# A change to a kernel

A Trainium2 kernel in raw Bass. Each change is traced through the code before it is run; then its result is given, and at the end why.

## The inputs

From the reference program:

~~~python
kernel_name = 'mk_conv_preact_d1_conv_nhwc512_r2_c3d0ce'
_drawn_inputs = setup_inputs
def setup_inputs(seed: int=0):
    np.random.seed(seed)
    _w = jnp.asarray
    def _rec_inputs():
        import jax
        import jax.numpy as jnp
        _gk = jax.random.key(seed)
        x = -0.0003957 + 1 * jax.random.normal(jax.random.fold_in(_gk, 1), (8, 56, 56, 256), jnp.float32)
        return x
    x = _rec_inputs()
    def _L0_conv_setup():
        import jax, jax.numpy as jnp
        import numpy as np
        DIM = 256
        HEADS = 8
        HEAD_DIM = DIM // HEADS
        N_WIN = 7
        TOPK = 4
        SCALE = DIM ** (-0.5)
        def _grid2seq(t, rs):
            B, C, H, W = t.shape
            rh, rw = (H // rs[0], W // rs[1])
            t = t.reshape(B, HEADS, HEAD_DIM, rh, rs[0], rw, rs[1])
            t = t.transpose(0, 1, 3, 5, 4, 6, 2)
            return (t.reshape(B, HEADS, rh * rw, rs[0] * rs[1], HEAD_DIM), rh, rw)
        def _seq2grid(t, rh, rw, rs):
            B, m, nreg, _, d = t.shape
            t = t.reshape(B, m, rh, rw, rs[0], rs[1], d)
            t = t.transpose(0, 1, 6, 2, 4, 3, 5)
            return t.reshape(B, m * d, rh * rs[0], rw * rs[1])
        key = jax.random.key(seed)
        ks = jax.random.split(key, 7)
        B, H, W = (8, 56, 56)
        x = jax.random.normal(ks[0], (B, H, W, DIM), dtype=jnp.float32)
        qkv_w = jax.random.normal(ks[1], (3 * DIM, DIM), dtype=jnp.float32) * DIM ** (-0.5)
        qkv_b = jnp.zeros((3 * DIM,), dtype=jnp.float32)
        lepe_w = jax.random.normal(ks[2], (DIM, 1, 3, 3), dtype=jnp.float32) * 0.1
        lepe_b = jnp.zeros((DIM,), dtype=jnp.float32)
        out_w = jax.random.normal(ks[3], (DIM, DIM), dtype=jnp.float32) * DIM ** (-0.5)
        out_b = jnp.zeros((DIM,), dtype=jnp.float32)
        return {'x': x, 'qkv_w': qkv_w, 'qkv_b': qkv_b, 'lepe_w': lepe_w, 'lepe_b': lepe_b, 'out_w': out_w, 'out_b': out_b}
    _L0_conv_all = _L0_conv_setup()
    _L0_conv_in = {k: v for k, v in _L0_conv_all.items() if k in ('qkv_w', 'qkv_b', 'lepe_w', 'lepe_b', 'out_w', 'out_b')}
    del _L0_conv_all
    return {'x': x, 'L0_conv_qkv_w': _L0_conv_in['qkv_w'], 'L0_conv_qkv_b': _L0_conv_in['qkv_b'], 'L0_conv_lepe_w': _L0_conv_in['lepe_w'], 'L0_conv_lepe_b': _L0_conv_in['lepe_b'], 'L0_conv_out_w': _L0_conv_in['out_w'], 'L0_conv_out_b': _L0_conv_in['out_b']}
def setup_inputs(seed=0):
    import zlib
    import numpy as np
    out = dict(_drawn_inputs(seed))
    spreads = {'L0_conv_qkv_b': (0.0, 0.1), 'L0_conv_lepe_b': (0.0, 0.1), 'L0_conv_out_b': (0.0, 0.1)}
    factors = {}
    for name, (base, spread) in spreads.items():
        noise = np.random.default_rng([zlib.crc32(name.encode()), seed]).standard_normal(out[name].shape)
        drawn = base * np.exp(spread * noise) if base else spread * noise
        out[name] = jnp.asarray(drawn.astype(out[name].dtype))
    for name, factor in factors.items():
        out[name] = (out[name] * factor).astype(out[name].dtype)
    return out
~~~

## The kernel

This version passes the check below. Lines that stand in the diff are not repeated here, as marked.

~~~python
from contextlib import ExitStack
import concourse.bass as bass
# ... lines 3 to 8 stand in the diff
P = 128
NB, H, W, C = 8, 56, 56, 256
HEADS, HD = 8, 32
NWIN, TOPK = 7, 4
RS = H // NWIN
RT = RS * RS
NREG = NWIN * NWIN
ROW = RS * W
TOK = H * W
KC = C // P
HG = P // HD
PAIRS = HEADS // 2
KEYS = TOPK * RT
CH = KEYS // P
TT = 2 * W
NT = ROW // TT
PADW = W + 2
GROUP = C // 32
# ... lines 27 to 32 stand in the diff
    x_img = x.rearrange("(b r) (j p) c -> b p (r j) c", b=NB, p=TT)
    with ExitStack() as ctx:
        def sb(name, shape, dt=F32):
            return ctx.enter_context(nc.sbuf_tensor(name, shape, dt))
        def sem(name):
            return ctx.enter_context(nc.semaphore(name))
        wqkv = sb("wqkv", [P, KC, 3 * C])
        wout = sb("wout", [P, KC, C])
        bqkv = sb("bqkv", [P, 3 * KC])
        bq_scaled = sb("bq_scaled", [P, KC])
        bout = sb("bout", [TT, C])
        taps = sb("taps", [P, KC, TAPS])
        btap = sb("btap", [P, KC])
        ident = sb("ident", [P, P])
        group = sb("group", [P, P])
        x_tok = sb("x_tok", [P, NWIN * NT * C])
        x_in = x_tok[0:TT, :].rearrange("p (t c) -> p t c", c=C)
        v_pad = x_tok[:, 0:KC * PADW * PADW].rearrange("p (k r c) -> p k r c", k=KC, r=PADW)
        xn = sb("xn", [P, KC, TOK])
        k_all = sb("k_all", [P, KC, TOK])
        v_tok = sb("v_tok", [RT, NREG, C])
        lepe = sb("lepe", [P, KC, TOK])
        q_blocks = sb("q_blocks", [P, KC, NWIN, HG, RT])
        o_row = sb("o_row", [P, KC, ROW])
        resid = sb("resid", [TT, NT, C])
        o_stage = sb("o_stage", [TT, NT, C])
        probs = sb("probs", [P, PAIRS, KEYS])
        v_row = probs[:, :, :].rearrange("p a b -> p (a b)")[:, 0:KC * ROW].rearrange("p (k t) -> p k t", k=KC)
        probs_t = sb("probs_t", [P, CH, HEADS * RT])
        k_sel = sb("k_sel", [P, 2, KC, KEYS])
        v_sel = sb("v_sel", [P, 2, CH, C])
        neg_max = sb("neg_max", [P, PAIRS])
        denom = sb("denom", [P, PAIRS])
        rdenom = sb("rdenom", [P, PAIRS])
        stats = sb("stats", [P, KC, NWIN, 6])
        mv = sb("mv", [P, KC, 2])
        dev = sb("dev", [P, KC])
        var2 = sb("var2", [P, KC])
        rstd = sb("rstd", [P, KC])
        neg_half = sb("neg_half", [P, KC])
        shift = sb("shift", [P, KC])
        x_sum = sb("x_sum", [P, KC, NREG])
        qk_mean = sb("qk_mean", [P, 2 * KC, NREG])
# ... lines 76 to 84 stand in the diff
        setup_done, zeros_done = sem("setup_done"), sem("zeros_done")
        x_turned, x_evac, stats_done, mean_done, mean_taken, var_done = map(
            sem, ("x_turned", "x_evac", "stats_done", "mean_done", "mean_taken", "var_done"))
        var_ready, scale_ready, row_normed, region_sums = map(sem, ("var_ready", "scale_ready", "row_normed", "region_sums"))
        var_eps, rstd_ready = sem("var_eps"), sem("rstd_ready")
        v_proj, k_proj, v_evac, k_evac, v_turned, v_tok_evac, pad_clear, pad_evac = map(
            sem, ("v_proj", "k_proj", "v_evac", "k_evac", "v_turned", "v_tok_evac", "pad_clear", "pad_evac"))
        means_proj, means_evac, affinity_done, top_done, lepe_done = map(
            sem, ("means_proj", "means_evac", "affinity_done", "top_done", "lepe_done"))
        q_proj, q_evac_act, q_evac_dve = sem("q_proj"), sem("q_evac_act"), sem("q_evac_dve")
        k_sel_done, scores_done, max_done, exp_done, probs_done = map(
            sem, ("k_sel_done", "scores_done", "max_done", "exp_done", "probs_done"))
        probs_turned, probs_t_evac, attn_done, o_row_done, out_proj, out_evac, resid_ready = map(
            sem, ("probs_turned", "probs_t_evac", "attn_done", "o_row_done", "out_proj", "out_evac", "resid_ready"))
        def by_region(flat):
            return flat.rearrange("p (g r c) -> p r g c", g=NWIN, r=RS)
        def by_image(flat):
            return flat.rearrange("p (r g c) -> p r g c", r=RS, g=NWIN)
        def q_block(s, k, h):
# ... lines 104 to 110 stand in the diff
        block = ctx.enter_context(nc.Block())
        @block.sync
        def _(sp):
            sp.dma_start(x_in, x_img[0]).then_inc(x_in_done, 16)
            sp.dma_start(ident[:], ident_d).then_inc(weights_in, 16)
            sp.dma_start(group[:], group_d).then_inc(weights_in, 16)
            sp.dma_start(wqkv[:], w_qkv.rearrange("(k p) o -> p k o", p=P)).then_inc(weights_in, 16)
            sp.dma_start(bqkv[:], b_qkv).then_inc(weights_in, 16)
            sp.dma_start(taps[:], w_tap).then_inc(weights_in, 16)
# ... lines 120 to 147 stand in the diff
                    sp.dma_start(x_in, x_img[b + 1]).then_inc(x_in_done, 16)
                with sp.Fori(1, NWIN) as rr:
                    store_row(b * NWIN + rr - 1)
                    regions(b, rr)
                store_row(b * NWIN + NWIN - 1)
# ... lines 153 to 159 stand in the diff
            pool.memset(q_blocks[:, :, :, :, :], 0.0).then_inc(zeros_done, 1)
            def add_bias(g):
                pool.wait_ge(resid_in, 16 * (g + 1))
                pool.tensor_tensor(resid[:], resid[:], bout[:, :].unsqueeze(1).to_broadcast([TT, NT, C]),
                                   ALU.add).then_inc(resid_ready, 1)
            def regions(b, rr):
# ... lines 166 to 180 stand in the diff
                pool.wait_ge(var_eps, b + 1)
                pool.tensor_tensor(rstd[:], var2[:], neg_half[:], ALU.pow).then_inc(rstd_ready, 1)
                wait_alone(pool, x_turned, KC * NWIN * (b + 1))
# ... lines 184 to 230 stand in the diff
                        n = KC * t + k
                        act.wait_ge(x_turned, KC * NWIN * b + n + 1)
                        act.copy(xn[:, k, ROW * t:ROW * (t + 1)], bank[n % 4][:, 0:ROW]).then_inc(x_evac, 1)
                act.wait_ge(scale_ready, b + 1)
                with act.Fori(0, NWIN) as rr:
                    g = b * NWIN + rr
# ... lines 237 to 244 stand in the diff
                                       bias=bqkv[:, 2 * KC + k:2 * KC + k + 1]).then_inc(v_evac, 1)
                    for k in range(KC):
                        act.wait_ge(k_proj, KC * g + k + 1)
# ... lines 248 to 254 stand in the diff
                act.wait_ge(means_proj, b + 1)
# ... lines 256 to 263 stand in the diff
            def settle(ins, base):
                own[0] += 1
                ins.then_inc(dve_self, 1)
                wait_alone(dve, dve_self, base + own[0])
            dve.wait_ge(weights_in, 16 * N_WEIGHTS)
# ... lines 269 to 276 stand in the diff
                for t in range(TAPS):
                    for k in range(KC):
                        src = v_pad[:, k, bass.ds(rr * RS + t // 3, RS), t % 3:t % 3 + W]
                        if t == 0:
                            ins = dve.tensor_scalar(o[k], src, taps[:, k, 0:1], btap[:, k:k + 1], ALU.mult, ALU.add)
                        else:
                            dve.wait_ge(dve_self, base + KC * (t - 1) + k + 1)
                            ins = dve.scalar_tensor_tensor(o[k], src, taps[:, k, t:t + 1], o[k], ALU.mult, ALU.add)
                        if t < TAPS - 1:
                            ins.then_inc(dve_self, 1)
                        elif k == KC - 1:
                            ins.then_inc(lepe_done, 1)
            def sums_row(b, rr):
                dve.wait_ge(row_normed, KC * (b * NWIN + rr + 1))
                for k in range(KC):
                    ins = dve.tensor_reduce(
# ... lines 293 to 351 stand in the diff
                own[0] = 0
                base = b * PER_IMAGE
                for k in range(KC):
                    last = dve.bn_aggr(mv[:, k, :], stats[:, k, :, :])
                last.then_inc(mean_done, 1)
                dve.wait_ge(mean_taken, b + 1)
                settle(dve.tensor_tensor(dev[:], mv[:, :, 0], bank[4][:, 0:KC], ALU.subtract), base)
                settle(dve.tensor_tensor(dev[:], dev[:], dev[:], ALU.mult), base)
                dve.tensor_tensor(var2[:], dev[:], mv[:, :, 1], ALU.add).then_inc(var_done, 1)
                dve.wait_ge(var_ready, b + 1)
                dve.tensor_scalar(var2[:], bank[5][:, 0:KC], EPS, None, ALU.add).then_inc(var_eps, 1)
                dve.wait_ge(rstd_ready, b + 1)
                dve.scalar_tensor_tensor(shift[:], bank[4][:, 0:KC], -1.0, rstd[:], ALU.mult,
                                         ALU.mult).then_inc(scale_ready, 1)
                sums_row(b, 0)
# ... lines 367 to 384 stand in the diff
            pe.wait_ge(zeros_done, 2)
            def project(dst, col, rr, done):
                for k in range(KC):
# ... lines 388 to 454 stand in the diff
                        last.then_inc(x_turned, 1)
                pe.wait_ge(mean_done, b + 1)
                pe.matmul(bank[4][:, 0:KC], group[:], mv[:, :, 0], start=True, stop=True).then_inc(mean_taken, 1)
# ... lines 458 to 475 stand in the diff
                            last = pe.transpose(bank[4 + reg // 2][0:RT, at:at + P],
                                                v_row[:, k, RT * reg:RT * (reg + 1)], ident[:])
# ... lines 478 to 499 stand in the diff
    from concourse.bass_utils import run_bass_kernel_spmd as run
    def chunked(a):
        a = np.asarray(a)
        return np.ascontiguousarray(np.moveaxis(a.reshape(-1, P, *a.shape[1:]), 0, 1))
    arrays = {
        "x": np.ascontiguousarray(np.asarray(x).reshape(NB * NWIN, ROW, C)),
        "w_qkv": np.ascontiguousarray(np.asarray(L0_conv_qkv_w).T),
        "w_out": np.ascontiguousarray(np.asarray(L0_conv_out_w).T),
        "b_qkv": chunked(L0_conv_qkv_b),
        "b_out": np.ascontiguousarray(np.broadcast_to(np.asarray(L0_conv_out_b), (TT, C))),
        "w_tap": chunked(np.asarray(L0_conv_lepe_w).reshape(C, TAPS)),
        "b_tap": chunked(L0_conv_lepe_b),
        "ident": np.eye(P, dtype=np.float32),
        "group": np.kron(np.eye(P // GROUP), np.full((GROUP, GROUP), 1.0 / GROUP)).astype(np.float32),
    }
    nc = bacc.Bacc("TRN2", target_bir_lowering=False, num_devices=1)
    args = [nc.dram_tensor(f"{n}_dram", list(a.shape), F32, kind="ExternalInput").ap() for n, a in arrays.items()]
    out = nc.dram_tensor("out_dram", [NB * NWIN, ROW, C], F32, kind="ExternalOutput").ap()
    attention_kernel(nc, *args, out)
    r = run(nc, [{f"{n}_dram": a for n, a in arrays.items()}], core_ids=[0])
    return r.results[0]["out_dram"].reshape(NB, H, W, C)
~~~

## The check

Each version is built for the chip and then run in the instruction-level simulator with its race detector on. The run must end, and the outputs must be finite and agree with the reference within bounds. A version can fail by a data race, a semaphore race, a deadlock, NaN or inf, wrong values, a read of memory that it has not written, or a refusal by the build. The simulator fills memory that was never written with NaN and refuses most reads of bytes that still belong to an earlier tile. The race detector takes semaphore waits and drains, with what follows from them, as order. Queue order serves between TensorE's matmuls and transposes, except in the row-tile case below; on another engine it does not order a compute instruction's write after an earlier compute instruction's read, whatever the distance. It also counts as data races, when nothing orders them, two engines on one PSUM bank and 32-partition quadrant, reads included; two matmuls from different row tiles of one tiling mode into one bank and quadrant; and two Pool instructions in which different Q7 cores both read or both write the same 16 partitions, the cores being counted from each operand's start partition. A wait on an engine's compute instruction covers its earlier compute instructions. Most reads of SBUF or PSUM bytes last written under another tensor's name are refused, padding included.

## Change 1, to the kernel above

~~~diff
--- before.py
+++ after.py
@@ -3,6 +3,7 @@
 from concourse import mybir
 F32 = mybir.dt.float32
 U32 = mybir.dt.uint32
+I32 = mybir.dt.int32
 ALU = mybir.AluOpType
 ACT = mybir.ActivationFunctionType
 AX = mybir.AxisListType
@@ -27,6 +28,10 @@
 EPS = 1e-5
 SCALE = C ** -0.5
 TAPS = 9
+IDX_BITS = 6
+BY_DMA = (0, 1, 3)
+BY_POOL = 2
+START = 1
 def attention_kernel(nc, x, w_qkv, w_out, b_qkv, b_out, w_tap, b_tap, ident_d, group_d, out):
     x_rows = x.rearrange("g (j p) c -> g p j c", p=TT)
     out_rows = out.rearrange("g (j p) c -> g p j c", p=TT)
@@ -76,9 +81,11 @@
         affinity = sb("affinity", [NREG, NREG])
         top = sb("top", [NREG, 8])
         top_idx = sb("top_idx", [NREG, 8], U32)
-        idx_row = sb("idx_row", [1, NREG * TOPK], U32)
+        packed_idx = sb("packed_idx", [NREG, TOPK], I32)
+        idx_row = sb("idx_row", [1, NREG], I32)
         bank = [ctx.enter_context(nc.psum_tensor(f"bank{i}", [P, 512], F32)) for i in range(8)]
         weights_in, x_in_done, idx_in = sem("weights_in"), sem("x_in_done"), sem("idx_in")
+        v_sel_done = sem("v_sel_done")
         v_sel_in = [sem("v_sel_in0"), sem("v_sel_in1")]
         resid_in, out_stored = sem("resid_in"), sem("out_stored")
         dve_self = sem("dve_self")
@@ -104,7 +111,13 @@
             return q_blocks[s, k, :, h, :].rearrange("p g (r c) -> p r g c", r=RS)
         def slot_uses(g, rc):
             return g * (4 if rc % 2 == 0 else 3) + rc // 2 + 1
+        q_bank = [bank[7], bank[3]]
         N_WEIGHTS = 8
+        def chosen(eng, rr, rc):
+            word = eng.value_load(idx_row[0:1, bass.ds(rr * NWIN + rc, 1)])
+            return [nc.s_assert_within((word >> (IDX_BITS * j)) & (2 ** IDX_BITS - 1), 0, NREG - 1,
+                                       skip_runtime_bounds_check_because="max_index gives one of the 49 regions")
+                    for j in range(TOPK)]
         def wait_alone(eng, semaphore, value):
             eng.wait_ge(semaphore, value)
             eng.wait_ge(weights_in, 16 * N_WEIGHTS)
@@ -120,28 +133,28 @@
             sp.dma_start(btap[:], b_tap).then_inc(weights_in, 16)
             sp.dma_start(wout[:], w_out.rearrange("(k p) o -> p k o", p=P)).then_inc(weights_in, 16)
             sp.dma_start(bout[:], b_out).then_inc(weights_in, 16)
+            sp.sem_inc(out_stored, START)
             def store_row(g):
-                sp.wait_ge(out_evac, 2 * g + 2)
+                sp.wait_ge(out_evac, START + 2 * g + 2)
                 sp.dma_start(out_rows[g], o_stage[:]).then_inc(out_stored, 16)
             def regions(b, rr):
                 g = b * NWIN + rr
                 for rc in range(NWIN):
                     r = g * NWIN + rc
-                    wait_alone(sp, attn_done, r - 1 if rc else r)
-                    for j in range(TOPK):
-                        reg = sp.value_load(idx_row[0:1, bass.ds((rr * NWIN + rc) * TOPK + j, 1)],
-                                            min_val=0, max_val=NREG - 1)
+                    reg = chosen(sp, rr, rc)
+                    wait_alone(sp, attn_done, START + (r - 1 if rc else r))
+                    for j in BY_DMA:
                         half = RT * (j % 2)
                         sp.dma_start(v_sel[half:half + RT, rc % 2, j // 2, :],
-                                     v_tok[:, bass.ds(reg, 1), :]).then_inc(v_sel_in[rc % 2], 16)
+                                     v_tok[:, bass.ds(reg[j], 1), :]).then_inc(v_sel_in[rc % 2], 16)
                     if rc == 2:
-                        sp.wait_ge(out_evac, 2 * g)
+                        sp.wait_ge(out_evac, START + 2 * g)
                         sp.dma_start(resid[:], x_rows[g]).then_inc(resid_in, 16)
             def image(b, last):
                 sp.wait_ge(top_done, b + 1)
-                sp.dma_start(idx_row[:], top_idx[:, 0:TOPK]).then_inc(idx_in, 16)
+                sp.dma_start(idx_row[:], packed_idx[:, 0:1]).then_inc(idx_in, 16)
                 wait_alone(sp, idx_in, 16 * (b + 1))
-                wait_alone(sp, v_tok_evac, 4 * NWIN * (b + 1))
+                wait_alone(sp, v_tok_evac, START + 4 * NWIN * (b + 1))
                 regions(b, 0)
                 if not last:
                     sp.wait_ge(lepe_done, NWIN * (b + 1))
@@ -153,7 +166,7 @@
             with sp.Fori(0, NB - 1) as b:
                 image(b, False)
             image(NB - 1, True)
-            sp.wait_ge(out_stored, 16 * NB * NWIN)
+            sp.wait_ge(out_stored, START + 16 * NB * NWIN)
         @block.gpsimd
         def _(pool):
             pool.memset(neg_half[:], -0.5).then_inc(zeros_done, 1)
@@ -166,15 +179,19 @@
                 g = b * NWIN + rr
                 for rc in range(NWIN):
                     r = g * NWIN + rc
-                    pool.wait_ge(scores_done, PAIRS * (r - 1) if rc else PAIRS * r)
+                    reg = chosen(pool, rr, rc)
+                    pool.wait_ge(scores_done, START + PAIRS * (r - 1 if rc else r))
                     for j in range(TOPK):
-                        reg = pool.value_load(idx_row[0:1, bass.ds((rr * NWIN + rc) * TOPK + j, 1)],
-                                              min_val=0, max_val=NREG - 1)
                         last = pool.tensor_copy(k_sel[:, rc % 2, :, RT * j:RT * (j + 1)],
-                                                k_all[:, :, bass.ds(reg * RT, RT)])
+                                                k_all[:, :, bass.ds(reg[j] * RT, RT)])
                     last.then_inc(k_sel_done, 1)
+                    pool.wait_ge(attn_done, START + (r - 1 if rc else r))
+                    pool.tensor_copy(v_sel[0:RT, rc % 2, 1, :],
+                                     v_tok[:, bass.ds(reg[BY_POOL], 1), :].rearrange("p n c -> p (n c)")
+                                     ).then_inc(v_sel_done, 1)
                     if rc == 4:
                         add_bias(g)
+            pool.sem_inc(pad_evac, START)
             pool.wait_ge(weights_in, 16 * N_WEIGHTS)
             with pool.Fori(0, NB) as b:
                 pool.wait_ge(zeros_done, 2)
@@ -184,47 +201,56 @@
                 pool.memset(v_pad[:, :, 0:PADW:PADW - 1, :], 0.0).then_inc(pad_clear, 1)
                 pool.memset(v_pad[:, :, 1:PADW - 1, 0:PADW:PADW - 1], 0.0).then_inc(pad_clear, 1)
                 with pool.Fori(0, NWIN) as rr:
-                    pool.wait_ge(v_evac, KC * (b * NWIN + rr + 1))
+                    pool.wait_ge(v_evac, START + KC * (b * NWIN + rr + 1))
                     for k in range(KC):
                         last = pool.tensor_copy(
                             v_pad[:, k, bass.ds(rr * RS + 1, RS), 1:1 + W].rearrange("p r (g c) -> p r g c", g=NWIN),
                             by_region(v_row[:, k, :]))
                     last.then_inc(pad_evac, 1)
                 pool.wait_ge(idx_in, 16 * (b + 1))
-                wait_alone(pool, k_evac, KC * NWIN * (b + 1))
+                wait_alone(pool, k_evac, START + KC * NWIN * (b + 1))
                 with pool.Fori(0, NWIN) as rr:
                     regions(b, rr)
         @block.scalar
         def _(act):
             act.wait_ge(weights_in, 16 * N_WEIGHTS)
             act.wait_ge(setup_done, 1)
-            def q_blocks_evac(g):
-                act.wait_ge(q_proj, 2 * g + 1)
-                for h in range(HG):
+            for s in (x_evac, v_evac, k_evac, v_tok_evac, probs_t_evac):
+                act.sem_inc(s, START)
+            def q_evac(g, k, heads):
+                act.wait_ge(q_proj, KC * g + k + 1)
+                for h in heads:
                     s = slice(HD * h, HD * (h + 1))
-                    last = act.activation(q_block(s, 0, h), by_image(bank[0][s, 0:ROW]), ACT.Identity,
-                                          bias=bq_scaled[s, 0:1], scale=SCALE)
+                    last = act.activation(q_block(s, k, h), by_image(q_bank[k][s, 0:ROW]), ACT.Identity,
+                                          bias=bq_scaled[s, k:k + 1], scale=SCALE)
                 last.then_inc(q_evac_act, 1)
-            def probs_t_out(r):
-                for c in range(CH):
-                    act.wait_ge(probs_turned, CH * r + c + 1)
-                    if c == 0:
-                        act.wait_ge(attn_done, r)
-                    act.copy(probs_t[:, c, :], bank[4 + c][:, :]).then_inc(probs_t_evac, 1)
-            def exps(r):
+            def probs_t_out(r, k):
+                act.wait_ge(probs_turned, KC * r + k + 1)
+                if k == 0:
+                    act.wait_ge(attn_done, START + r)
+                act.copy(probs_t[:, k, :], bank[4 + k][:, :]).then_inc(probs_t_evac, 1)
+            def exp(r, p):
+                act.wait_ge(max_done, PAIRS * r + p + 1)
+                act.activation(probs[:, p, :], bank[p][:, 0:KEYS], ACT.Exp, bias=neg_max[:, p:p + 1],
+                               accum_out=denom[:, p:p + 1]).then_inc(exp_done, 1)
+            def regions(b, rr, last):
+                g = b * NWIN + rr
                 for p in range(PAIRS):
-                    act.wait_ge(max_done, PAIRS * r + p + 1)
-                    if p == 0:
-                        act.wait_ge(probs_turned, CH * r)
-                    act.activation(probs[:, p, :], bank[p][:, 0:KEYS], ACT.Exp, bias=neg_max[:, p:p + 1],
-                                   accum_out=denom[:, p:p + 1]).then_inc(exp_done, 1)
-            def regions(b, rr):
-                g = b * NWIN + rr
-                q_blocks_evac(g)
-                for rc in range(NWIN):
+                    exp(g * NWIN, p)
+                for rc in range(NWIN - 1):
                     r = g * NWIN + rc
-                    exps(r)
-                    probs_t_out(r)
+                    exp(r + 1, 0)
+                    exp(r + 1, 1)
+                    probs_t_out(r, 0)
+                    exp(r + 1, 2)
+                    probs_t_out(r, 1)
+                    exp(r + 1, 3)
+                if not last:
+                    q_evac(g + 1, 0, range(HG))
+                for k in range(KC):
+                    probs_t_out(g * NWIN + NWIN - 1, k)
+                if not last:
+                    q_evac(g + 1, 1, range(HG // 2))
             with act.Fori(0, NB) as b:
                 for t in range(NWIN):
                     for k in range(KC):
@@ -237,8 +263,8 @@
                     for k in range(KC):
                         act.activation(xn[:, k, bass.ds(rr * ROW, ROW)], xn[:, k, bass.ds(rr * ROW, ROW)], ACT.Identity,
                                        bias=shift[:, k:k + 1], scale=rstd[:, k:k + 1]).then_inc(row_normed, 1)
-                    act.wait_ge(v_turned, 4 * g)
-                    act.wait_ge(pad_evac, g)
+                    act.wait_ge(v_turned, START + 4 * g)
+                    act.wait_ge(pad_evac, START + g)
                     for k in range(KC):
                         act.wait_ge(v_proj, KC * g + k + 1)
                         act.activation(by_region(v_row[:, k, :]), by_image(bank[2 + k][:, 0:ROW]), ACT.Identity,
@@ -248,7 +274,7 @@
                         act.activation(by_region(k_all[:, k, bass.ds(rr * ROW, ROW)]), by_image(bank[k][:, 0:ROW]),
                                        ACT.Identity, bias=bqkv[:, KC + k:KC + k + 1]).then_inc(k_evac, 1)
                     for m in range(4):
-                        act.wait_ge(v_turned, 4 * g + m + 1)
+                        act.wait_ge(v_turned, START + 4 * g + m + 1)
                         n = min(2, NWIN - 2 * m)
                         act.copy(v_tok[:, bass.ds(rr * NWIN + 2 * m, n), :],
                                  bank[4 + m][0:RT, 0:n * C].rearrange("p (n c) -> p n c", n=n)).then_inc(v_tok_evac, 1)
@@ -256,8 +282,11 @@
                 for m in range(2 * KC):
                     act.activation(qk_mean[:, m, :], bank[0][:, NREG * m:NREG * (m + 1)], ACT.Identity,
                                    bias=bqkv[:, m:m + 1], scale=1.0 / RT).then_inc(means_evac, 1)
-                with act.Fori(0, NWIN) as rr:
-                    regions(b, rr)
+                q_evac(b * NWIN, 0, range(HG))
+                q_evac(b * NWIN, 1, range(HG // 2))
+                with act.Fori(0, NWIN - 1) as rr:
+                    regions(b, rr, False)
+                regions(b, NWIN - 1, True)
         @block.vector
         def _(dve):
             own = [0]
@@ -269,8 +298,9 @@
             dve.tensor_scalar(bq_scaled[:], bqkv[:, 0:KC], SCALE, None, ALU.mult).then_inc(setup_done, 1)
             PER_REGION = PAIRS
             SELF_A2 = 2
-            SELF_TOP = 2
+            SELF_TOP = 5
             LEPE_ROW = KC * (TAPS - 1)
+            IN_B = SELF_A2 + SELF_TOP + NWIN * LEPE_ROW
             PER_IMAGE = SELF_A2 + SELF_TOP + NWIN * LEPE_ROW + NREG * PER_REGION
             def lepe_row(base, rr):
                 o = [lepe[:, k, bass.ds(rr * ROW, ROW)].rearrange("p (r c) -> p r c", c=W) for k in range(KC)]
@@ -293,59 +323,72 @@
                         x_sum[:, k, bass.ds(rr * NWIN, NWIN)],
                         xn[:, k, bass.ds(rr * ROW, ROW)].rearrange("p (r g c) -> p g r c", r=RS, g=NWIN), AX.XY, ALU.add)
                 ins.then_inc(region_sums, 1)
-            def q_blocks_evac(g):
-                dve.wait_ge(q_proj, 2 * g + 2)
-                for h in range(HG):
+            for s in (out_evac, o_row_done):
+                dve.sem_inc(s, START)
+            def q_evac(g):
+                dve.wait_ge(q_proj, KC * g + KC)
+                for h in range(HG // 2, HG):
                     s = slice(HD * h, HD * (h + 1))
-                    last = dve.tensor_scalar(q_block(s, 1, h), by_image(bank[1][s, 0:ROW]), SCALE,
+                    last = dve.tensor_scalar(q_block(s, 1, h), by_image(q_bank[1][s, 0:ROW]), SCALE,
                                              bq_scaled[s, 1:2], ALU.mult, ALU.add)
                 last.then_inc(q_evac_dve, 1)
-            def out_row(g):
-                dve.wait_ge(resid_ready, g + 1)
-                dve.wait_ge(out_stored, 16 * g)
-                for m in range(2):
-                    dve.wait_ge(out_proj, 2 * g + m + 1)
-                    dve.tensor_tensor(o_stage[:, 2 * m:2 * m + 2, :],
-                                      bank[2 + m][0:TT, :].rearrange("p (j c) -> p j c", j=2),
-                                      resid[:, 2 * m:2 * m + 2, :], ALU.add).then_inc(out_evac, 1)
+            def out_half(g, m):
+                if m == 0:
+                    dve.wait_ge(resid_ready, g + 1)
+                    dve.wait_ge(out_stored, START + 16 * g)
+                dve.wait_ge(out_proj, 2 * g + m + 1)
+                dve.tensor_tensor(o_stage[:, 2 * m:2 * m + 2, :],
+                                  bank[7][0:TT, :].rearrange("p (j c) -> p j c", j=2),
+                                  resid[:, 2 * m:2 * m + 2, :], ALU.add).then_inc(out_evac, 1)
             def maximum(r, p):
-                dve.wait_ge(scores_done, PAIRS * r + p + 1)
+                dve.wait_ge(scores_done, START + PAIRS * r + p + 1)
                 dve.tensor_reduce(neg_max[:, p:p + 1], bank[p][:, 0:KEYS], AX.X, ALU.max,
                                   negate=True).then_inc(max_done, 1)
-            def divide(r, p, base):
+            def invert(r, p):
                 dve.wait_ge(exp_done, PAIRS * r + p + 1)
                 dve.reciprocal(rdenom[:, p:p + 1], denom[:, p:p + 1]).then_inc(dve_self, 1)
+            def divide(p, base):
                 dve.wait_ge(dve_self, base + p + 1)
                 dve.tensor_scalar(probs[:, p, :], probs[:, p, :], rdenom[:, p:p + 1], None,
                                   ALU.mult).then_inc(probs_done, 1)
             def take_region(r, b, rr, rc):
-                dve.wait_ge(attn_done, r + 1)
+                dve.wait_ge(attn_done, START + r + 1)
                 cols = slice(RS * rc, RS * (rc + 1))
                 dve.tensor_tensor(o_row[:, :, :].rearrange("p k (r c) -> p k r c", c=W)[:, :, :, cols],
                                   bank[6][:, 0:KC * RT].rearrange("p (k r c) -> p k r c", k=KC, r=RS),
                                   lepe[:, :, bass.ds(rr * ROW, ROW)].rearrange("p k (r c) -> p k r c", c=W)[:, :, :, cols],
                                   ALU.add).then_inc(o_row_done, 1)
-            def regions(b, rr, first):
+            def regions(b, rr, first, last):
                 g = b * NWIN + rr
-                q_blocks_evac(g)
-                if not first:
-                    out_row(g - 1)
                 for rc in range(NWIN):
                     r = g * NWIN + rc
-                    base = b * PER_IMAGE + SELF_A2 + SELF_TOP + NWIN * LEPE_ROW + (rr * NWIN + rc) * PER_REGION
-                    for p in range(3):
-                        maximum(r, p)
-                    divide(r, 0, base)
+                    base = b * PER_IMAGE + IN_B + (rr * NWIN + rc) * PER_REGION
+                    maximum(r, 0)
+                    maximum(r, 1)
+                    if rc == 0 and not first:
+                        out_half(g - 1, 0)
+                    invert(r, 0)
+                    divide(0, base)
+                    invert(r, 1)
+                    if rc > 1:
+                        take_region(r - 2, b, rr, rc - 2)
+                    divide(1, base)
+                    maximum(r, 2)
                     maximum(r, 3)
-                    for p in range(1, PAIRS):
-                        divide(r, p, base)
-                    if rc > 0:
-                        take_region(r - 1, b, rr, rc - 1)
+                    if rc == 0 and not first:
+                        out_half(g - 1, 1)
+                    invert(r, 2)
+                    divide(2, base)
+                    invert(r, 3)
+                    divide(3, base)
+                take_region(g * NWIN + NWIN - 2, b, rr, NWIN - 2)
+                if not last:
+                    q_evac(g + 1)
                 take_region(g * NWIN + NWIN - 1, b, rr, NWIN - 1)
             with dve.Fori(0, NB) as b:
                 for t in range(NWIN):
                     for k in range(KC):
-                        dve.wait_ge(x_evac, KC * NWIN * b + KC * t + k + 1)
+                        dve.wait_ge(x_evac, START + KC * NWIN * b + KC * t + k + 1)
                         last = dve.bn_stats(stats[:, k, t, :], xn[:, k, ROW * t:ROW * (t + 1)])
                 last.then_inc(stats_done, 1)
                 wait_alone(dve, stats_done, b + 1)
@@ -367,18 +410,30 @@
                 wait_alone(dve, pad_clear, 2 * (b + 1))
                 with dve.Fori(1, NWIN) as rr:
                     sums_row(b, rr)
-                    dve.wait_ge(pad_evac, b * NWIN + rr + 1)
+                    dve.wait_ge(pad_evac, START + b * NWIN + rr + 1)
                     lepe_row(b * PER_IMAGE + SELF_A2 + (rr - 1) * LEPE_ROW, rr - 1)
-                lepe_row(b * PER_IMAGE + SELF_A2 + (NWIN - 1) * LEPE_ROW, NWIN - 1)
-                own[0] = SELF_A2 + NWIN * LEPE_ROW
+                own[0] = SELF_A2 + (NWIN - 1) * LEPE_ROW
                 dve.wait_ge(affinity_done, b + 1)
-                settle(dve.tensor_copy(affinity[:], bank[7][0:NREG, 0:NREG]), base)
+                settle(dve.tensor_copy(affinity[:], bank[6][0:NREG, 0:NREG]), base)
                 settle(dve.max(top[:], affinity[:]), base)
-                dve.max_index(top_idx[:], top[:], affinity[:]).then_inc(top_done, 1)
-                regions(b, 0, True)
-                with dve.Fori(1, NWIN) as rr:
-                    regions(b, rr, False)
-                out_row(b * NWIN + NWIN - 1)
+                settle(dve.max_index(top_idx[:], top[:], affinity[:]), base)
+                word = top_idx[:, TOPK - 1:TOPK]
+                for j in range(TOPK - 2, -1, -1):
+                    ins = dve.scalar_tensor_tensor(packed_idx[:, j:j + 1], word, float(2 ** IDX_BITS),
+                                                   top_idx[:, j:j + 1], ALU.mult, ALU.add)
+                    word = packed_idx[:, j:j + 1]
+                    if j:
+                        settle(ins, base)
+                    else:
+                        ins.then_inc(top_done, 1)
+                lepe_row(base + SELF_A2 + SELF_TOP + (NWIN - 1) * LEPE_ROW, NWIN - 1)
+                q_evac(b * NWIN)
+                regions(b, 0, True, False)
+                with dve.Fori(1, NWIN - 1) as rr:
+                    regions(b, rr, False, False)
+                regions(b, NWIN - 1, False, True)
+                for m in range(2):
+                    out_half(b * NWIN + NWIN - 1, m)
         @block.tensor
         def _(pe):
             pe.wait_ge(weights_in, 16 * N_WEIGHTS)
@@ -388,67 +443,85 @@
                     last = pe.matmul(dst[:, 0:ROW], wqkv[:, k, col:col + P], xn[:, k, bass.ds(rr * ROW, ROW)],
                                      start=(k == 0), stop=(k == KC - 1))
                 last.then_inc(done, 1)
-            def out_row(g):
-                pe.wait_ge(o_row_done, NWIN * (g + 1))
-                for m in range(2):
-                    for j in (2 * m, 2 * m + 1):
-                        for k in range(KC):
-                            last = pe.matmul(bank[2 + m][0:TT, C * (j % 2):C * (j % 2 + 1)],
-                                             o_row[:, k, TT * j:TT * (j + 1)], wout[:, k, :],
-                                             start=(k == 0), stop=(k == KC - 1))
-                    last.then_inc(out_proj, 1)
-            def scores(r, rc):
-                pe.wait_ge(k_sel_done, r + 1)
-                for p in range(PAIRS):
-                    k, h = divmod(2 * p, HG)
-                    pe.matmul(bank[p][:, 0:KEYS], q_blocks[:, k, rc, h:h + 2, :].rearrange("p h t -> p (h t)"),
-                              k_sel[:, rc % 2, k, :], start=True, stop=True).then_inc(scores_done, 1)
-            def turn_probs(r):
-                pe.wait_ge(probs_t_evac, CH * r)
-                for p in range(PAIRS):
-                    pe.wait_ge(probs_done, PAIRS * r + p + 1)
-                    for c in range(CH):
-                        t = pe.transpose(bank[4 + c][:, P * p:P * (p + 1)], probs[:, p, P * c:P * (c + 1)], ident[:])
-                        if p == PAIRS - 1:
-                            t.then_inc(probs_turned, 1)
+            for s in (scores_done, attn_done, v_turned):
+                pe.sem_inc(s, START)
+            def out_half(g, m):
+                if m == 0:
+                    pe.wait_ge(o_row_done, START + NWIN * (g + 1))
+                    pe.wait_ge(q_evac_act, KC * g + KC - 1)
+                pe.wait_ge(out_evac, START + 2 * g + m)
+                for j in (2 * m, 2 * m + 1):
+                    for k in range(KC):
+                        last = pe.matmul(bank[7][0:TT, C * (j % 2):C * (j % 2 + 1)],
+                                         o_row[:, k, TT * j:TT * (j + 1)], wout[:, k, :],
+                                         start=(k == 0), stop=(k == KC - 1))
+                last.then_inc(out_proj, 1)
+            def scores(r, rc, p):
+                if p == 0:
+                    pe.wait_ge(k_sel_done, r + 1)
+                k, h = divmod(2 * p, HG)
+                pe.matmul(bank[p][:, 0:KEYS], q_blocks[:, k, rc, h:h + 2, :].rearrange("p h t -> p (h t)"),
+                          k_sel[:, rc % 2, k, :], start=True, stop=True).then_inc(scores_done, 1)
+            def turn_probs(r, p):
+                k = p // 2
+                if p % 2 == 0:
+                    pe.wait_ge(probs_t_evac, START + KC * (r - 1) + k + 1)
+                pe.wait_ge(probs_done, PAIRS * r + p + 1)
+                for c in range(CH):
+                    at = P * (CH * (p % 2) + c)
+                    t = pe.transpose(bank[4 + k][:, at:at + P], probs[:, p, P * c:P * (c + 1)], ident[:])
+                if p % 2:
+                    t.then_inc(probs_turned, 1)
             def attend(g, r, rc):
-                pe.wait_ge(probs_t_evac, CH * (r + 1))
-                pe.wait_ge(v_sel_in[rc % 2], 16 * TOPK * slot_uses(g, rc))
-                pe.wait_ge(o_row_done, r)
-                for k in range(KC):
+                pe.wait_ge(v_sel_in[rc % 2], 16 * len(BY_DMA) * slot_uses(g, rc))
+                pe.wait_ge(v_sel_done, r + 1)
+                pe.wait_ge(o_row_done, START + r)
+                for k in range(KC):
+                    pe.wait_ge(probs_t_evac, START + KC * r + k + 1)
                     for c in range(CH):
                         for h in range(HG):
                             head = HG * k + h
+                            at = RT * (2 * CH * (h // 2) + 2 * c + h % 2)
                             last = pe.matmul(bank[6][HD * h:HD * (h + 1), RT * k:RT * (k + 1)],
                                              v_sel[:, rc % 2, c, HD * head:HD * (head + 1)],
-                                             probs_t[:, c, RT * head:RT * (head + 1)],
+                                             probs_t[:, k, at:at + RT],
                                              start=(c == 0), stop=(c == CH - 1))
                 last.then_inc(attn_done, 1)
-            def regions(b, rr, first):
+            def regions(b, rr, first, last):
                 g = b * NWIN + rr
-                for k in range(KC):
-                    project(bank[k], P * k, rr, q_proj)
+                pe.wait_ge(q_evac_act, KC * g + 1)
+                scores(g * NWIN, 0, 0)
+                scores(g * NWIN, 0, 1)
                 if not first:
-                    out_row(g - 1)
-                pe.wait_ge(q_evac_act, g + 1)
+                    out_half(g - 1, 0)
+                pe.wait_ge(q_evac_act, KC * g + 2)
                 pe.wait_ge(q_evac_dve, g + 1)
+                scores(g * NWIN, 0, 2)
+                scores(g * NWIN, 0, 3)
                 if not first:
-                    pe.wait_ge(out_evac, 2 * g)
-                scores(g * NWIN, 0)
+                    out_half(g - 1, 1)
                 for rc in range(NWIN):
                     r = g * NWIN + rc
-                    turn_probs(r)
-                    if rc + 1 < NWIN:
-                        scores(r + 1, rc + 1)
-                    attend(g, r, rc)
+                    if rc == NWIN - 1 and not last:
+                        pe.wait_ge(out_evac, START + 2 * g)
+                        project(q_bank[0], 0, rr + 1, q_proj)
+                    for p in range(PAIRS):
+                        turn_probs(r, p)
+                        if rc + 1 < NWIN:
+                            scores(r + 1, rc + 1, p)
+                        if p == 1 and rc:
+                            attend(g, r - 1, rc - 1)
+                if not last:
+                    project(q_bank[1], P, rr + 1, q_proj)
+                attend(g, g * NWIN + NWIN - 1, NWIN - 1)
             with pe.Fori(0, NB) as b:
                 pe.wait_ge(x_in_done, 16 * (b + 1))
-                pe.wait_ge(out_evac, 2 * NWIN * b)
+                pe.wait_ge(out_evac, START + 2 * NWIN * b)
                 for t in range(NWIN):
                     for k in range(KC):
                         n = KC * t + k
                         if n >= 4:
-                            pe.wait_ge(x_evac, KC * NWIN * b + n - 3)
+                            pe.wait_ge(x_evac, START + KC * NWIN * b + n - 3)
                         for j in range(NT):
                             last = pe.transpose(bank[n % 4][:, TT * j:TT * (j + 1)],
                                                 x_in[:, NT * t + j, P * k:P * (k + 1)], ident[0:TT, 0:TT])
@@ -458,18 +531,18 @@
                 pe.wait_ge(var_done, b + 1)
                 pe.matmul(bank[5][:, 0:KC], group[:], var2[:], start=True, stop=True).then_inc(var_ready, 1)
                 pe.wait_ge(scale_ready, b + 1)
-                wait_alone(pe, x_evac, KC * NWIN * (b + 1))
+                wait_alone(pe, x_evac, START + KC * NWIN * (b + 1))
                 with pe.Fori(0, NWIN) as rr:
                     g = b * NWIN + rr
                     pe.wait_ge(row_normed, KC * (g + 1))
-                    pe.wait_ge(v_evac, KC * g)
+                    pe.wait_ge(v_evac, START + KC * g)
                     for k in range(KC):
                         project(bank[2 + k], 2 * C + P * k, rr, v_proj)
-                    pe.wait_ge(k_evac, KC * g)
+                    pe.wait_ge(k_evac, START + KC * g)
                     for k in range(KC):
                         project(bank[k], C + P * k, rr, k_proj)
-                    pe.wait_ge(v_evac, KC * (g + 1))
-                    wait_alone(pe, v_tok_evac, 4 * g)
+                    pe.wait_ge(v_evac, START + KC * (g + 1))
+                    wait_alone(pe, v_tok_evac, START + 4 * g)
                     for reg in range(NWIN):
                         for k in range(KC):
                             at = C * (reg % 2) + P * k
@@ -478,22 +551,26 @@
                         if reg % 2 or reg == NWIN - 1:
                             last.then_inc(v_turned, 1)
                 pe.wait_ge(region_sums, NWIN * (b + 1))
-                pe.wait_ge(k_evac, KC * NWIN * (b + 1))
+                pe.wait_ge(k_evac, START + KC * NWIN * (b + 1))
                 for m in range(2 * KC):
                     for k in range(KC):
                         last = pe.matmul(bank[0][:, NREG * m:NREG * (m + 1)], wqkv[:, k, P * m:P * (m + 1)],
                                          x_sum[:, k, :], start=(k == 0), stop=(k == KC - 1))
                 last.then_inc(means_proj, 1)
                 pe.wait_ge(means_evac, 2 * KC * (b + 1))
-                pe.wait_ge(v_tok_evac, 4 * NWIN * (b + 1))
-                for k in range(KC):
-                    last = pe.matmul(bank[7][0:NREG, 0:NREG], qk_mean[:, k, :], qk_mean[:, KC + k, :],
+                pe.wait_ge(v_tok_evac, START + 4 * NWIN * (b + 1))
+                for k in range(KC):
+                    last = pe.matmul(bank[6][0:NREG, 0:NREG], qk_mean[:, k, :], qk_mean[:, KC + k, :],
                                      start=(k == 0), stop=(k == KC - 1))
                 last.then_inc(affinity_done, 1)
-                regions(b, 0, True)
-                with pe.Fori(1, NWIN) as rr:
-                    regions(b, rr, False)
-                out_row(b * NWIN + NWIN - 1)
+                for k in range(KC):
+                    project(q_bank[k], P * k, 0, q_proj)
+                regions(b, 0, True, False)
+                with pe.Fori(1, NWIN - 1) as rr:
+                    regions(b, rr, False, False)
+                regions(b, NWIN - 1, False, True)
+                for m in range(2):
+                    out_half(b * NWIN + NWIN - 1, m)
 def kernel(x, L0_conv_qkv_w, L0_conv_qkv_b, L0_conv_lepe_w, L0_conv_lepe_b, L0_conv_out_w, L0_conv_out_b):
     import numpy as np
     import concourse.bacc as bacc
~~~

### Trace

1. Hunks in order.
- Constants `I32`, `IDX_BITS`, `BY_DMA`, `BY_POOL`, `START = 1`.
- `packed_idx` [49,4] I32, `idx_row` [1,49], semaphore `v_sel_done`.
- `q_bank = [bank[7], bank[3]]`; `chosen` unpacks four indices from one word.
- SP: `out_stored` pre-incremented, three `v_sel` DMAs, waits raised by `START`.
- Pool: copies `v_tok` into `v_sel[0:RT, rc % 2, 1, :]`; `pad_evac` pre-incremented.
- ACT: five pre-increments; `q_evac`, `exp`, `probs_t_out` interleaved; the `probs_turned` wait before the exps is gone.
- DVE: `SELF_TOP = 5`, index packing, `invert`/`divide`, `out_half` from bank 7, affinity from bank 6.
- PE: per-pair `scores`/`turn_probs`, delayed `attend`, Q projection into `q_bank`, `out_half` into bank 7.

2. Pre-increments. Each `sem_inc(s, START)` is issued by the engine that later produces `s`, ahead of its producers. The least value waited for is now 1, for example `attn_done` at r=0: `START + r` = 1. `out_stored` runs 1, 17, 33; waits are `START + 16 * g`, and the end wait is 1 + 896. The counts fit. Does `sp.sem_inc(out_stored, START)` break the DMA rule? The Trainium skill, "DMA: Bandwidth & Descriptors", says a DMA semaphore should be zero at first DMA use and be waited on in multiples of 16. Here every wait is shifted by exactly 1, so a wait still needs all 16 increments. The printed lines show no check that would refuse it; this stays a moderate risk.

3. Packing. Largest word: 48·(1+64+4096+262144) = 12,782,640, below 2^24 = 16,777,216, exact in fp32. j=2: `top3*64 + top2`; j=1 and j=0 repeat, so index j sits at bits 6j, as `chosen` reads it. Each step reads the previous word after `settle`. Settles: copy, max, max_index, j=2, j=1: five, equal to `SELF_TOP`. `dve_self` order: 2, then 6·16 = 96 lepe increments, `own[0]` = 98, five settles to 103, last `lepe_row` at base 2+5+96 = 103, ending at 119 = `IN_B`. `PER_IMAGE` = 119+196 = 315.

4. `idx_row` overwrite for image b+1. SP waits `top_done` b+2, behind PE's `affinity_done`, behind all attends of image b, which waited `v_sel_done`. Pool's `value_load`s precede those increments.

5. Pool's new read of `v_tok`. Pool waits `idx_in` and `k_evac`, not `v_tok_evac`. Is the write ordered? PE waits `v_tok_evac >= START + 4*NWIN*(b+1)` before the affinity matmul; `affinity_done` → `top_done` → `idx_in` → Pool. Closed by that chain. The write to the slot waits `attn_done >= START + r - 1`, meaning attend(r−2), from rc=2 on the last reader of slot `rc % 2`, is done; at rc=1 the last reader is attend(r−3), which that count covers too; at rc=0 it waits for attend(r−1), since rc=6 also used slot 0. The DMAs j=0,1,3 fill [0:64,c0], [64:128,c0], [64:128,c1]; Pool fills [0:64,c1]. All operands of Pool copies start at partition 0, so cores 0–3 keep their own partitions against the neighbouring `k_sel` copies and `add_bias`.

6. Bank p (scores) against its readers. scores(r+1,p) follows `turn_probs(r,p)`, which waits `probs_done >= 4r+p+1`: divide after invert after `exp_done`, after `max_done`. Both readers of bank p are finished. DVE max and ACT exp on one bank are ordered by `max_done`. At rc=0 all turns of r−1 precede on PE.

7. Removed wait: exp(r+1,p) overwrites `probs[:, p]` read by `turn_probs(r,p)`. exp waits `max_done`, max waits `scores_done` for scores(r+1,p), issued after `turn_probs(r,p)` on PE; a wait on that matmul covers the earlier transposes. At rc=0 likewise. `neg_max[p]` is rewritten after the same chain through exp(r,p); `denom[p]` after divide(r,p); `rdenom[p]` is rewritten by invert(r+1,p), whose `exp_done` wait descends from `probs_done` of divide(r,p).

8. Banks 4/5. `turn_probs(r,p even)` waits `START + 2(r−1)+k+1`: r=0 gives 0 and 1; r=7,k=1 gives 15 = 1+14 evacuations, the last being (6,1). Correct. Image start: bank 4/5 evacuations of `v_tok` are covered by PE's `v_tok_evac` wait. Layout: column `P*(2*(p%2)+c)` + 64·(h%2); attend reads `RT*(4*(h//2)+2c+h%2)` = 256(h//2)+128c+64(h%2). They match. `probs_t_out(r,0)` waits attend(r−1) before overwriting both halves' predecessor reads; (r,1) follows that wait.

9. Bank 7. `project(q_bank[0])` at rc=6 waits `out_evac >= START+2g`, both halves of row g−1 read. PE `out_half(g−1,0)` waits `q_evac_act >= 2(g−1)+1`; ACT's read of bank 7 for row g is increment 2g+1. Is that too low? `regions` opens with `pe.wait_ge(q_evac_act, KC * g + 1)` before `out_half`, which closes it. Half 1 waits `out_evac` for half 0. First projection of an image follows the `v_tok_evac` wait (bank 7 read at m=3) and the image-start `out_evac` wait.

10. Bank 3. `project(q_bank[1], P, rr+1)` comes after turn(6,3), so scores(6,3)'s readers are done. ACT reads partitions 0–63 (heads 0,1), DVE 64–127 (heads 2,3): different quadrants, which the Trainium skill, "PSUM — Partial Sum Buffer", reports as clean. scores(g·7,0,3) waits `q_evac_act >= 2g+2` and `q_evac_dve >= g+1`. At image start, bank 3's `v_evac` read is behind `START + KC*(g+1)`. `q_blocks` writes wait `q_proj`, after all scores of row g on PE.

11. Bank 6. The affinity write follows the `v_tok_evac` wait and image-start `out_evac`. attend(first) waits `v_sel_in`, behind `top_done`, behind the DVE copy. attend(r) waits `o_row_done >= START+r`, take(r−1). take(r) overwrites `o_row` columns read by PE `out_half(g−1,1)`; attend(7g) is issued after it, and `attn_done` covers it. `lepe` last row versus `take_region`: dependencies run through `dve_self` waits up to the last tap; the final tap increments only `lepe_done`. Is its read ordered? Row 6 is read after SP's `lepe_done` wait, which precedes the `v_sel` DMAs of rows 1–6 when `not last`. For image 7 that wait is skipped, but later DVE instructions (`invert`, then `divide`'s `dve_self` wait) cover earlier ones.

12. Deadlock, middle trip. PE: turn(r,0), sc(r+1,0), turn(r,1), sc(r+1,1), attend(r−1), turn(r,2). attend(r−1) needs pto(r−1,1), which ACT issues after exp(r,2); max(r,2) follows take(r−2), divide(r,1) on DVE, needing attend(r−2), already issued, and sc(r,2), issued earlier. It needs `v_sel_done` r: Pool needs attend(r−3) and, for k copies, earlier scores. Pool's k copies for r+1 come after its v copy of r, needing attend(r−2): done before sc(r+1,0).

13. Row edge. PE: attend(5), turns(6,2..3), project bank 3, attend(6). ACT: q_evac(g+1,0), pto(6,0) needs attend(5), pto(6,1), q_evac(g+1,1). DVE: take(5), q_evac, take(6). Pool rc=0 copies k before waiting attend(6). DVE `out_half(g−1,0)` follows max 0,1 only; PE's comes after sc 0,1 and needs take(6). PE half 1 follows sc 2,3 and needs DVE half 0; DVE half 1 follows max 2,3. `resid_ready` comes at rc=4 from a DMA at rc=2 waiting `out_evac` 2g, met at rc=0. No cycle appears.

14. Weighing. No fault is shown by the printed lines. Open risks: register pressure from four unpacked indices per region inside loops, mixed U32/I32 operands, and the pre-incremented DMA semaphore. The riskiest new access is PE's `out_half` write to bank 7 against ACT's Q read, closed by `pe.wait_ge(q_evac_act, KC * g + 1)`. The forecast is a pass.

Verdict before the run: it passes the check (chance of passing: 62 in 100).

### Result

The version passed the check.

## Why change 1 passed

A near version failed with a data race:

~~~text
RaceCondition: Serialization hazard (Pool instruction with Q7 core 4 writing SBUF partitions 64-79 then Pool instruction with Q7 core 0 writing SBUF partitions 64-79): the earlier instruction is Pool instruction #28 and engine Pool is only synchronized with Pool instructions through #24 when the current instruction issues; two Q7 cores both reading, or both writing, the same 16 SBUF partitions at the same time can corrupt data and hang the Pool engine (seen on trn2 hardware). Make the Pool engine wait for the earlier instruction's completion before it issues the current one.
Earlier instruction:
[cut]
~~~

From that version to this one:

~~~diff
--- before.py
+++ after.py
@@ -30,5 +30,6 @@
 TAPS = 9
 IDX_BITS = 6
-BY_DMA = 3
+BY_DMA = (0, 1, 3)
+BY_POOL = 2
 START = 1
 def attention_kernel(nc, x, w_qkv, w_out, b_qkv, b_out, w_tap, b_tap, ident_d, group_d, out):
@@ -143,5 +144,5 @@
                     reg = chosen(sp, rr, rc)
                     wait_alone(sp, attn_done, START + (r - 1 if rc else r))
-                    for j in range(BY_DMA):
+                    for j in BY_DMA:
                         half = RT * (j % 2)
                         sp.dma_start(v_sel[half:half + RT, rc % 2, j // 2, :],
@@ -186,11 +187,10 @@
                     last.then_inc(k_sel_done, 1)
                     pool.wait_ge(attn_done, START + (r - 1 if rc else r))
-                    pool.tensor_copy(v_sel[RT:2 * RT, rc % 2, 1, :],
-                                     v_tok[:, bass.ds(reg[BY_DMA], 1), :].rearrange("p n c -> p (n c)")
+                    pool.tensor_copy(v_sel[0:RT, rc % 2, 1, :],
+                                     v_tok[:, bass.ds(reg[BY_POOL], 1), :].rearrange("p n c -> p (n c)")
                                      ).then_inc(v_sel_done, 1)
                     if rc == 4:
                         add_bias(g)
-            for s in (pad_evac,):
-                pool.sem_inc(s, START)
+            pool.sem_inc(pad_evac, START)
             pool.wait_ge(weights_in, 16 * N_WEIGHTS)
             with pool.Fori(0, NB) as b:
@@ -474,5 +474,5 @@
                     t.then_inc(probs_turned, 1)
             def attend(g, r, rc):
-                pe.wait_ge(v_sel_in[rc % 2], 16 * BY_DMA * slot_uses(g, rc))
+                pe.wait_ge(v_sel_in[rc % 2], 16 * len(BY_DMA) * slot_uses(g, rc))
                 pe.wait_ge(v_sel_done, r + 1)
                 pe.wait_ge(o_row_done, START + r)
~~~

The tightest place is Pool's new copy into `v_sel`. The check's rule, repeated in the message, is that two unordered Pool instructions race when different Q7 cores both write the same 16 partitions, cores counted from each operand's start partition.

The near version wrote `v_sel[RT:2 * RT, rc % 2, 1, :]`: with `RT` = 64, core 0 writes partitions 64-79. The `k_sel[:, rc % 2, ...]` copies issued just before start at partition 0, so core 4 writes 64-79 there. That matches the message; the earlier instruction is cut, so it is likely the last `k_sel` copy. The wait between them is on `attn_done`, whose count names earlier regions and does not cover that copy.

This version writes `v_sel[0:RT, rc % 2, 1, :]` from `v_tok[:, bass.ds(reg[BY_POOL], 1), :]`, both from partition 0, so cores 0-3 hold partitions 0-63 as in the neighbouring copies. Index 2 belongs there (`half` = 0, chunk 1), and `BY_DMA = (0, 1, 3)` leaves partitions 64-127 to DMA. `len(BY_DMA)` keeps three DMAs per slot use.

The Trainium skill, "GPSIMD Engine Reference", says consecutive Pool instructions do not synchronise the cores. The message says this hazard was seen on trn2; no run of either version on a chip is shown.

The trace in hindsight. Step 5 decided it: "All operands of Pool copies start at partition 0".

Step 2 is false at "The least value waited for is now 1": PE's wait on the pre-incremented `probs_t_evac` at r=0, k=0 is for 1 + 2·(−1) + 0 + 1 = 0, as step 8 itself counts ("r=0 gives 0 and 1"). The slip does no harm: that wait passes at once, and the `v_tok_evac` wait named in step 8 already covers bank 4 there.

Step 11's `lepe` closure leans on SP's `lepe_done` wait and, for image 7, on `divide`'s `dve_self` wait. The pass settles, for build and simulator only, the doubts on registers, mixed U32/I32 operands and pre-incremented `out_stored`.

To carry over. When a gather is moved from DMA to a Pool copy, compare each operand's start partition with those of the neighbouring Pool instructions; an output starting at partition 64 beside one that starts at 0 and reaches past 64 needs a completion wait or an explicit drain between them under this check, or the piece should stay on DMA.
